# A change to a kernel

A Trainium2 kernel in Tile. Each change is traced through the code before it is run; then its result is given, and at the end why.

## The inputs

From the reference program:

~~~python
kernel_name = 'mk_recurrent_d2_jaxref_r8_4ca49e'
~~~

The reference program's inputs, by name, type and shape:

~~~text
L0_attn_x: float32 [2, 1024, 256]
L0_attn_W_Q: float32 [256, 256]
L0_attn_W_K: float32 [128, 256]
L0_attn_W_V: float32 [128, 256]
L0_attn_W_O: float32 [256, 256]
L0_ffn_lut: float32 [16]
L0_ffn_gate_idx: int32 [688, 256]
L0_ffn_up_idx: int32 [688, 256]
L0_ffn_down_idx: int32 [256, 688]
L1_attn_Wx: float32 [256, 256]
L1_attn_Ww: float32 [256, 256]
L1_attn_bw: float32 [256]
L1_attn_Wk: float32 [256, 256]
L1_attn_Wv: float32 [256, 256]
L1_attn_Wr: float32 [256, 256]
L1_attn_Wout: float32 [256, 256]
L1_attn_gamma: float32 [256]
L1_attn_beta: float32 [256]
L1_ffn_gate_w: float32 [8, 256]
L1_ffn_expert_gate: float32 [8, 176, 256]
L1_ffn_expert_up: float32 [8, 176, 256]
L1_ffn_expert_down: float32 [8, 256, 176]
L1_ffn_shared_gate: float32 [352, 256]
L1_ffn_shared_up: float32 [352, 256]
L1_ffn_shared_down: float32 [256, 352]
~~~

## The kernel

This version passes the check below. Parts that the changes do not touch are left out, as marked.

~~~python
import math
from contextlib import ExitStack
import numpy as np
import concourse.bass as bass
import concourse.tile as tile
from concourse import mybir
from concourse.bass import ts
from concourse._compat import with_exitstack
F32 = mybir.dt.float32
I32 = mybir.dt.int32
AF = mybir.ActivationFunctionType
ALU = mybir.AluOpType
AX = mybir.AxisListType
P = 128
B = 2
S = 1024
NT = B * S
NTC = NT // P
CPB = S // P
E = 256
KC = E // P
NBLK = NT // 512
BC = 512 // P
EPS = 1e-5
HD = 16
KV = 8
SLOT = 32
NQT = 4
HS = 24
INTER = 688
LUT = 16
F0 = [(i * P, min(P, INTER - i * P)) for i in range((INTER + P - 1) // P)]
NF0 = len(F0)
WLUT = 2 * KC * INTER + NF0 * E
NLEV = 7
HALF = P // 2
NH = 64
NE = 8
EI = 176
EH = EI // 2
SH_CH = 2 * EI
FS = [(i * P, min(P, SH_CH - i * P)) for i in range((SH_CH + P - 1) // P)]
NFS = len(FS)
NTILE = (2 * NT + NE * (P - 1)) // P
C_ID = 0
C_BEF = P
C_COL = 2 * P
C_TOK = 3 * P
C_TIL = C_TOK + NTC
# ... lines 50 to 53 left out
):
    with ExitStack() as st:
        att = st.enter_context(tc.tile_pool(name="att", bufs=1))
        att2 = st.enter_context(tc.tile_pool(name="att2", bufs=2))
        psum = bass.MemoryType.PSUM
        one = st.enter_context(tc.tile_pool(name="one", bufs=3, space=psum))
        ctxp = st.enter_context(tc.tile_pool(name="ctxp", bufs=1, space=psum))
        def bank(name):
            return one.tile([P, 512], F32, tag="one", name=name)
# ... lines 63 to 86 left out
        def stats(b, lo):
            mv = att.tile([P, BC, 2], F32, name=f"mv_a{b}_{lo}")
            for k in range(BC):
                bst = att2.tile([P, 6], F32, tag="bst", name=f"bst_a{b}_{lo + k}", bufs=4)
                nc.vector.bn_stats(bst, xs[:, b * CPB + lo + k, :])
                nc.vector.bn_aggr(mv[:, k, :], bst)
            rstd = att.tile([P, BC], F32, name=f"rstd_a{b}_{lo}")
            nc.scalar.activation(rstd, mv[:, :, 1], AF.Sqrt, bias=epst)
            nc.vector.reciprocal(rstd, rstd)
            for k in range(BC):
                mvs[b, lo + k] = mv[:, k, 0:1]
                rstds[b, lo + k] = rstd[:, k : k + 1]
# ... lines 99 to 161 left out
        LSTEP = WLUT // 8
        codes = {}
        def decode(piece, j):
            at = slice(piece * LSTEP, (piece + 1) * LSTEP)
            if j == 0:
                codes[piece] = att2.tile([P, LSTEP], I32, tag="idx", name=f"idx_{piece}")
                nc.sync.dma_start(codes[piece], idx_d[:, at])
            dst = wlut[:, at]
            if j:
                dst = att2.tile([P, LSTEP], F32, tag="pick", name=f"pick_{piece}_{j}", bufs=1)
            nc.gpsimd.tensor_scalar(
                dst, codes[piece], float(j), lut[:, j : j + 1], ALU.is_equal, ALU.mult
            )
            if j:
# ... lines 176 to 182 stand in the diff
            for c in range(BC):
                nc.tensor.transpose(ps[:, ts(c, P)], qns[b][:, T, BC * h + c], ident)
            qT = att2.tile([P, 512], F32, tag=tag, name=f"{tag}_{g}_{h}")
            nc.scalar.copy(qT, ps)
            qTs[tag, g, h] = qT
        def largest(n, pair, apart=False):
            g, u = divmod(n, 16)
            b, T = divmod(g, NQT)
            c, half = divmod(u, 2)
            if (g, c) not in tops:
                tops[g, c] = att2.tile([P, 2, 4], F32, tag="top", name=f"top_{g}_{c}", bufs=4)
# ... lines 194 to 196 left out
                ps = big.tile([P, 2, 512], F32, tag="big", name=f"mx_{n}_{pair}")
                banks = [ps[:, k, :] for k in range(2)]
            qT = qTs["qTa", g, c // BC]
            for k in range(2):
                i = 2 * pair + k
                at = slice(SLOT * i, SLOT * (i + 1))
# ... lines 203 to 237 left out
        def gather(n):
# ... lines 239 to 244 left out
            if k == 0:
                cxs[g, h] = ctxp.tile([P, 512], F32, tag="cx", name=f"cx_{g}_{h}")
# ... lines 247 to 259 left out
        def divide(g, h):
            b, T = divmod(g, NQT)
            if b not in ctxs:
                ctxs[b] = att.tile([P, CPB, E], F32, tag="ctx", name=f"ctx_{b}")
            ps = bank(f"ctp_{g}_{h}")
            ct = cts.pop((g, h))
            for c in range(BC):
                nc.tensor.transpose(ps[:, ts(c, P)], ct[:, ts(c, P)], ident)
            psv = ps.rearrange("p (c i d) -> p c i d", c=BC, i=4)
            rd = att2.tile([P, BC, 4, 1], F32, tag="rd", name=f"rd_{g}_{h}")
            nc.vector.reciprocal(rd, psv[:, :, :, HD : HD + 1])
            nc.vector.tensor_tensor(
                ctxs[b][:, ts(h, BC), ts(T, 4 * HD)].rearrange("p c (i d) -> p c i d", i=4),
                psv[:, :, :, 0:HD],
# ... lines 274 to 286 stand in the diff
                    po[:, 0:E], cT[:, kc, :], wo[:, kc, :], start=(kc == 0), stop=(kc == KC - 1)
                )
            nc.scalar.copy(s_sb[:, t, :], po[:, 0:E])
        stats(0, 0)
        for c in range(BC):
            norm(0, c)
        turn_x(0, 0)
        stats(0, BC)
# ... lines 295 to 310 left out
        fill, proj = [], []
# ... lines 312 to 323 left out
        def top(pair, apart=False):
# ... lines 325 to 331 left out
            "g01 w20 w21 m1 g31 w23 w22 m0 g11 w02 w33 m0 g20 w31 w00 m1 m1 w01 w30 w11 m1 w10"
            " w03 m0 w12 m0 w13 w32"
        ).split()
        PERIODS = UNITS // 4
        beside = None
# ... lines 337 to 343 stand in the diff
                elif op[0] == "m":
                    top(int(op[1]))
                elif op[0] == "g":
                    gather(4 * (r - int(op[2])) + int(op[1]))
                if op == "m1" and q == 15:
                    for _ in range(4):
                        if decodes:
# ... lines 351 to 359 stand in the diff
            if half < 2 * GROUPS:
# ... lines 361 to 374 stand in the diff
                if f:
                    f.pop(0)()
@with_exitstack
def two_layer_kernel(
    ctx: ExitStack,
    tc: tile.TileContext,
    x_d,
    wqkv_d,
    wo_d,
# ... lines 384 to 389 stand in the diff
    gate_d,
    wgu_d,
    wd_d,
    wgs_d,
    wds_d,
    cst_d,
    msk_d,
    out_d,
):
    nc = tc.nc
    ctx.enter_context(tc.manual_schedule())
    pers = ctx.enter_context(tc.tile_pool(name="pers", bufs=1))
    small = ctx.enter_context(tc.tile_pool(name="small", bufs=2))
    hbm = ctx.enter_context(tc.tile_pool(name="hbm", bufs=1, space=bass.MemoryType.DRAM))
    def bank2(name):
        return big.tile([P, 2, 512], F32, tag="big", name=name)
    def bank1(name):
        return acc.tile([P, 512], F32, tag="acc", name=name)
    xs = pers.tile([P, NTC, E], F32, name="xs")
# ... lines 409 to 413 left out
    ident = cst[:, C_ID : C_ID + P]
    before = cst[:, C_BEF : C_BEF + P]
    cols = cst[:, C_COL : C_COL + P]
    tokid = cst[:, C_TOK : C_TOK + NTC]
    firsts = cst[:, C_TIL : C_TIL + NTILE + 1]
# ... lines 419 to 421 left out
    xnT = pers.tile([P, KC, NT], F32, name="xnT")
    s_sb = pers.tile([P, NTC, E], F32, name="s_sb")
# ... lines 424 to 428 left out
        ps = bank2(name)
        for kc in range(KC):
# ... lines 431 to 433 left out
    def merge(*streams):
        order = sorted(
            ((k + 0.5) / len(st), i, k) for i, st in enumerate(streams) for k in range(len(st))
        )
        for _, i, k in order:
            streams[i][k]()
    big = ctx.enter_context(tc.tile_pool(name="big", bufs=2, space=bass.MemoryType.PSUM))
    ffw = ctx.enter_context(ExitStack())
    wpool = ffw.enter_context(tc.tile_pool(name="ffw", bufs=1, side="right"))
# ... lines 443 to 445 left out
    wd0 = wlut[:, 2 * KC * INTER :].rearrange("p (k f) -> p k f", k=NF0)
    hT0 = {}
    def gate_up0(n, f, which):
        if f == 0 and which == 0:
            hT0[n] = pool0[0].tile([P, NF0, 512], F32, tag="hT", name=f"h0_{n}")
        lo, sz = F0[f]
        if which == 0:
            hT0["ps"] = bank2(f"gu0_{n}_{f}")
        ps = hT0["ps"]
        w = (wg0, wu0)[which]
        for kc in range(KC):
            nc.tensor.matmul(
                ps[:sz, which, :],
                w[:, kc, lo : lo + sz],
                xnT[:, kc, ts(n, 512)],
                start=(kc == 0),
                stop=(kc == KC - 1),
            )
        if which == 1:
# ... lines 465 to 474 stand in the diff
            lambda n=n, f=f, w=w: gate_up0(n, f, w)
# ... lines 476 to 525 stand in the diff
            st = small.tile([P, 6], F32, tag="bst", name=f"bst_{name}_{k}", bufs=4)
            nc.vector.bn_stats(st, src)
            nc.vector.bn_aggr(mv[:, k, :], st)
        sd = small.tile([P, BC], F32, tag="sd", name=f"sd_{name}")
        nc.scalar.activation(sd, mv[:, :, 1], AF.Sqrt, bias=epst)
# ... lines 531 to 538 stand in the diff
            xn = small.tile([P, E], F32, tag="xn", name=f"xn1_{t}", bufs=4)
            normalize(xn, xs[:, t, :], mv[:, k, 0:1], rstd[:, k : k + 1])
            nc.sync.dma_start(xn_h[ts(t, P), :], xn)
            rows.append(xn)
        xrows[n] = rows
        mv2, _, rstd2 = stats(rows, f"c{n}")
        mean = moe.tile([P, BC], F32, name=f"mean2_{n}")
        nc.vector.tensor_tensor(mean, mv2[:, :, 0], sd, ALU.mult)
        nc.vector.tensor_tensor(mean, mean, mv[:, :, 0], ALU.add)
        scale = moe.tile([P, BC], F32, name=f"scale2_{n}")
        nc.vector.tensor_tensor(scale, rstd, rstd2, ALU.mult)
        means2[n], scales2[n] = mean, scale
    def turn1(n):
        ps = transpose_block(xrows.pop(n), f"x1Tp_{n}")
        nc.scalar.copy(xnT[:, :, ts(n, 512)], ps)
    def logits(n):
        ps = bank1(f"logits_{n}")
        psv = ps[:, 0 : BC * NE].rearrange("p (t e) -> p t e", e=NE)
        for k in range(BC):
            for kc in range(KC):
                nc.tensor.matmul(
                    psv[:, k, :],
                    xnT[:, kc, ts(n * BC + k, P)],
                    gate[:, kc, :],
                    start=(kc == 0),
                    stop=(kc == KC - 1),
                )
        nc.vector.tensor_copy(pl[:, ts(n, BC), :], psv)
# ... lines 567 to 601 stand in the diff
            for kc in range(KC):
                nc.tensor.matmul(
                    ps[:sz, which, :],
                    wgs[:, kc, which * SH_CH + lo : which * SH_CH + lo + sz],
                    xnT[:, kc, ts(n, 512)],
                    start=(kc == 0),
                    stop=(kc == KC - 1),
# ... lines 609 to 772 stand in the diff
        xg = mt.tile([P, E], F32, tag="xg", name=f"xg_{i}", bufs=3)
        nc.gpsimd.indirect_dma_start(
            out=xg[:],
            out_offset=None,
            in_=xn_h[:, :],
            in_offset=bass.IndirectOffsetOnAxis(ap=who[:, i : i + 1], axis=0),
        )
        tiles["x", i] = xg
    def turn_x(i):
        ps = bank1(f"xgT_{i}")
        xg = tiles.pop(("x", i))
        for kc in range(KC):
# ... lines 785 to 788 left out
    def gate_up(i):
        e = nc.tensor.value_load(what[0:1, i : i + 1], min_val=0, max_val=NE - 1)
        tiles["e", i] = e
        ps = bank1(f"gue_{i}")
        xT = tiles.pop(("xT", i))
        for kc in range(KC):
# ... lines 795 to 801 left out
        sg = mt.tile([P, EI], F32, tag="sge", name=f"sge_{i}")
        nc.scalar.activation(sg, ps[:, 0:EI], AF.Silu)
        nc.vector.tensor_tensor(sg, sg, ps[:, EI : 2 * EI], ALU.mult)
        tiles["h", i] = sg
    def turn_h(i):
        ps = bank1(f"hgT_{i}")
        h = tiles.pop(("h", i))
# ... lines 809 to 815 stand in the diff
        e, hT = tiles.pop(("e", i)), tiles.pop(("hT", i))
        for k in range(2):
            nc.tensor.matmul(
                ps[:, 0:E],
                hT[:, k, :],
                wd[:, k, bass.ds(e * E, E)],
# ... lines 822 to 827 left out
    def experts():
        steps = []
# ... lines 830 to 836 left out
        return steps
    def collect(t):
        for k in range(2):
            yk = mt.tile([P, E], F32, tag=f"yk{k}", name=f"yk_{t}_{k}", bufs=YB)
            nc.gpsimd.indirect_dma_start(
                out=yk[:],
                out_offset=None,
                in_=y_h[:, :],
# ... lines 845 to 891 stand in the diff
        rows = []
        for k in range(BC):
            t = n * BC + k
            x2 = small.tile([P, E], F32, tag="xn", name=f"x2_{t}", bufs=4)
            normalize(x2, xs[:, t, :], means2[n][:, k : k + 1], scales2[n][:, k : k + 1])
            rows.append(x2)
        B_[n, "rows"] = rows
    def turn2(n):
# ... lines 900 to 916 stand in the diff
                nc.tensor.matmul(
                    pp[:, m, :],
                    wt[:, kc, ts(m, P)],
                    B_[n, "x"][:, kc, :],
                    start=(kc == 0),
                    stop=(kc == KC - 1),
                )
        bufs = 2 if what_ == "k" else 1
        dst = rec.tile([P, KC, 512], F32, tag=f"{what_}T", name=f"{what_}T_{n}", bufs=bufs)
        if what_ == "a":
            for m in range(KC):
                nc.scalar.activation(
                    dst[:, m, :], pp[:, m, :], AF.Sigmoid, bias=nbw[:, m : m + 1], scale=-1.0
                )
        elif what_ == "r":
            nc.scalar.activation(dst, pp, AF.Sigmoid)
        else:
            nc.scalar.copy(dst, pp)
        B_[n, what_] = dst
    def values(n, k):
        if k == 0:
            B_[n, "v"] = rec2.tile([P, BC, E], F32, tag="v", name=f"v_{n}")
        pp = bank1(f"vp_{n}_{k}")
        ppv = pp.rearrange("p (k d) -> p k d", k=2)
        for k2 in range(2):
            for kc in range(KC):
# ... lines 943 to 949 stand in the diff
        nc.scalar.copy(B_[n, "v"][:, k : k + 2, :], ppv)
    def inputs(n):
        return (
            [lambda: rows2(n), lambda: turn2(n)]
            + [lambda q=q: project(n, q) for q in "ark"]
            + [lambda k=k: values(n, k) for k in range(0, BC, 2)]
        )
    def diagonal(n, m):
        if m == 0:
            for par in range(2):
                at = half(par)
                nc.vector.tensor_tensor(rd[at, par], B_[n, "r"][at], B_[n, "a"][at], ALU.mult)
        ps = bank2(f"dia_{n}_{m}")
        psv = ps.rearrange("p a (c s) -> p a c s", c=BC)
        for c in range(BC):
            for par in range(2):
                at = half(par)
# ... lines 967 to 979 left out
    def level(n, lev):
# ... lines 981 to 989 left out
        ps = bank2(f"lev_{n}_{lev}")
        psv = ps.rearrange("p h (c a s) -> p (h c) a s", c=BC, a=2)
# ... lines 992 to 1005 left out
        for par in range(2):
            nc.vector.tensor_tensor(
                rv[:, par, :, 1, :],
                rv[:, par, :, 1, :],
                dec[:, :, 0:1].to_broadcast([P, q, m]),
                ALU.mult,
            )
        nc.vector.tensor_tensor(
# ... lines 1014 to 1019 stand in the diff
            .rearrange("p (n s) -> p n s", s=m)
            .unsqueeze(1)
            .to_broadcast([P, 16, nb, m]),
            ps.rearrange("p h (q n s) -> p (h q) n s", n=nb, s=m),
# ... lines 1024 to 1062 left out
    def reads(n):
        v = B_[n, "v"]
        py = bank2(f"y_{n}")
        pyv = py.rearrange("p m (c s) -> p m c s", c=BC)
        for c in range(BC):
# ... lines 1068 to 1077 left out
            for m in range(KC):
                for par in range(2):
                    at = half(par)
# ... lines 1081 to 1087 left out
        yT = rec.tile([P, KC, 512], F32, tag="yT", name=f"yT_{n}")
        nc.scalar.copy(yT, py)
        B_[n, "y"] = yT
    def result(n, k):
        po = bank1(f"s1_{n}_{k}")
        pov = po.rearrange("p (k d) -> p k d", k=2)
        for k2 in range(2):
            for m in range(KC):
# ... lines 1096 to 1102 stand in the diff
        nc.scalar.copy(s_sb[:, n * BC + k : n * BC + k + 2, :], pov)
    def recur(n):
        return (
            [lambda m=m: diagonal(n, m) for m in range(KC)]
            + [lambda lev=lev: level(n, lev) for lev in range(NLEV)]
# ... lines 1108 to 1144 stand in the diff
def _qkv_rows():
    q = np.empty((2, 2 * KV, 8), np.int64)
    k = np.empty((2, KV, 8), np.int64)
    for half in range(2):
        for dd in range(8):
            d = 8 * half + dd
            for hs in range(2 * KV):
                T, i = divmod(hs, 4)
# ... lines 1153 to 1158 left out
def _constants():
    f = np.float32
    pos = np.arange(S, dtype=f)
# ... lines 1162 to 1171 left out
    msk = np.zeros((P, NLEV, HALF), np.int32)
# ... lines 1173 to 1177 left out
def _arrays(i):
# ... lines 1179 to 1185 left out
    wo = _chunks(i["L0_attn_W_O"][:, rows].T, KC)
    down0 = np.zeros((NF0 * P, E), i["L0_ffn_down_idx"].dtype)
    down0[:INTER] = i["L0_ffn_down_idx"].T
    idx = np.concatenate(
        [
            _chunks(i["L0_ffn_gate_idx"].T, KC).reshape(P, -1),
            _chunks(i["L0_ffn_up_idx"].T, KC).reshape(P, -1),
            _chunks(down0, NF0).reshape(P, -1),
# ... lines 1194 to 1202 stand in the diff
    ds = np.zeros((NFS * P, E), np.float32)
    ds[:SH_CH] = i["L1_ffn_shared_down"].T
    down = i["L1_ffn_expert_down"].reshape(NE, E, 2, EH).transpose(3, 2, 0, 1)
    rope, cst, msk = _constants()
    arrays = {
        "x": i["L0_attn_x"].reshape(NT, E),
        "wqkv": _chunks(wqkv, KC),
        "wo": wo,
# ... lines 1211 to 1216 stand in the diff
        "gate": _chunks(i["L1_ffn_gate_w"].T, KC),
        "wgu": _chunks(gu.reshape(NE * 2 * EI, E).T, KC),
        "wd": down.reshape(EH, 2, NE * E),
        "wgs": _chunks(gs.T, KC),
        "wds": _chunks(ds, NFS),
        "cst": cst,
        "msk": msk,
    }
    return {f"in_{n}": np.ascontiguousarray(a) for n, a in arrays.items()}
def kernel(**inputs):
# ... lines 1227 to 1230 left out
    args = [
        nc.dram_tensor(n, a.shape, mybir.dt.from_np(a.dtype), kind="ExternalInput").ap()
# ... lines 1233 to 1239 left out
~~~

## The check

Each version is built for the chip and then run in the instruction-level simulator with its race detector on. The run must end, and the outputs must be finite and agree with the reference within bounds. A version can fail by a data race, a semaphore race, a deadlock, NaN or inf, wrong values, a read of memory that it has not written, or a refusal by the build. The simulator fills memory that was never written with NaN and refuses most reads of bytes that still belong to an earlier tile. Tile gives a tile its slot at its first write; tiles of one tag take their slots in the order in which the code first writes them, while other ready work may be reordered; a deadlock over slots is found when the kernel is built. The race detector takes semaphore waits and drains, with what follows from them, as order. Queue order serves between TensorE's matmuls and transposes, except in the row-tile case below; on another engine it does not order a compute instruction's write after an earlier compute instruction's read, whatever the distance. It also counts as data races, when nothing orders them, two engines on one PSUM bank and 32-partition quadrant, reads included; two matmuls from different row tiles of one tiling mode into one bank and quadrant; and two Pool instructions in which different Q7 cores both read or both write the same 16 partitions, the cores being counted from each operand's start partition. A wait on an engine's compute instruction covers its earlier compute instructions. Most reads of SBUF or PSUM bytes last written under another tensor's name are refused, padding included.

## Change 1, to the kernel above

~~~diff
--- before.py
+++ after.py
@@ -176,7 +176,12 @@
                 nc.gpsimd.tensor_tensor(wlut[:, at], wlut[:, at], dst, ALU.add)
         GROUPS = B * NQT
         UNITS = 16 * GROUPS
-        qTs, tops, es, cxs, cts, ctxs = {}, {}, {}, {}, {}, {}
+        qTs, tops, es, cxs, cts, ctxs, cTs = {}, {}, {}, {}, {}, {}, {}
+        def projections(b):
+            return [lambda: turn_c(b, 0)] + [
+                lambda c=c: (turn_c(b, c + 1) if c + 1 < CPB else None, project(b, c))
+                for c in range(CPB)
+            ]
         def turn_q(g, h, tag):
             b, T = divmod(g, NQT)
             ps = bank(f"{tag}p_{g}_{h}")
@@ -274,13 +279,17 @@
                 rd.to_broadcast([P, BC, 4, HD]),
                 ALU.mult,
             )
-        def project(b, c):
+        def turn_c(b, c):
             t = b * CPB + c
             ps = bank(f"cTp_{t}")
             for kc in range(KC):
                 nc.tensor.transpose(ps[:, ts(kc, P)], ctxs[b][:, c, ts(kc, P)], ident)
             cT = att2.tile([P, KC, P], F32, tag="cT", name=f"cT_{t}")
             nc.scalar.copy(cT, ps[:, 0:E].rearrange("p (k s) -> p k s", k=KC))
+            cTs[t] = cT
+        def project(b, c):
+            t = b * CPB + c
+            cT = cTs.pop(t)
             po = bank(f"so_{t}")
             for kc in range(KC):
                 nc.tensor.matmul(
@@ -337,7 +346,7 @@
         for r in range(PERIODS + 1):
             last = r == PERIODS
             if not ahead[1] and beside is None:
-                beside = tail()
+                beside = tail(bank)
             for q, op in enumerate(ORDER):
                 if op[0] == "w" and not last:
                     weigh(4 * r + int(op[1]), int(op[2]))
@@ -351,9 +360,8 @@
                             decode(*decodes.pop(0))
                     if fill:
                         fill.pop(0)()
-                    for f in proj[:2]:
-                        f()
-                    del proj[:2]
+                    if proj:
+                        proj.pop(0)()
                 if beside and q in (2, 6, 11, 15, 20, 24):
                     beside.pop(0)()
             half = (r + 1) // 2 if r % 2 else (r + 4) // 2
@@ -361,14 +369,13 @@
                 turn_q(half // 2, half % 2, "qTb" if r % 2 else "qTa")
             if fill:
                 fill.pop(0)()
-            for f in proj[:2]:
-                f()
-            del proj[:2]
+            if proj:
+                proj.pop(0)()
             if r >= 2 and r % 2 == 0:
                 g, h = divmod(r // 2 - 1, 2)
                 divide(g, h)
                 if h == 1 and g % NQT == NQT - 1:
-                    proj += [lambda b=g // NQT, c=c: project(b, c) for c in range(CPB)]
+                    proj += projections(g // NQT)
         assert not (fill or decodes)
         while proj or beside:
             for f in (proj, beside):
@@ -384,6 +391,7 @@
     rope_d,
     lut_d,
     idx_d,
+    fold_d,
     w1_d,
     gb_d,
     bw_d,
@@ -465,10 +473,26 @@
             sg = pool0[0].tile([P, 512], F32, tag="sg", name=f"sg0_{n}_{f}")
             nc.scalar.activation(sg[:sz], ps[:sz, 0, :], AF.Silu)
             nc.vector.tensor_tensor(hT0[n][:sz, f, :], sg[:sz], ps[:sz, 1, :], ALU.mult)
+    def down0(n, k, bank):
+        t = n * BC + k
+        po = bank(f"d0_{t}")
+        for f, (lo, sz) in enumerate(F0):
+            nc.tensor.matmul(
+                po[:, 0:E],
+                hT0[n][:sz, f, ts(k, P)],
+                wd0[:sz, f, :],
+                start=(f == 0),
+                stop=(f == NF0 - 1),
+            )
+        g = pool0[0].tile([P, E], F32, tag="g", name=f"g0_{t}")
+        nc.scalar.activation(g, po[:, 0:E], AF.Silu)
+        sgt = pool0[0].tile([P, E], F32, tag="sgt", name=f"sgt0_{t}")
+        nc.gpsimd.tensor_tensor(sgt, s_sb[:, t, :], g, ALU.mult)
+        nc.gpsimd.tensor_tensor(xs[:, t, :], xs[:, t, :], sgt, ALU.add)
     EARLY = 2
     pool0 = []
     seq0 = ExitStack()
-    def tail():
+    def tail(bank):
         seq0.close()
         pool0.append(ffw.enter_context(tc.tile_pool(name="ff0", bufs=2, side="right")))
         return [
@@ -476,50 +500,34 @@
             for n in range(EARLY)
             for f in range(NF0)
             for w in range(2)
-        ]
+        ] + [lambda n=n, k=k: down0(n, k, bank) for n in range(EARLY) for k in range(BC)]
     b0 = seq0.enter_context(tc.tile_pool(name="b0", bufs=1, side="right"))
     attention(
         nc, tc, big, b0, small, xs, xnT, s_sb, wlut, ident, epst, wqkv_d, rope_d, lut_d, idx_d, wo_d, tail
     )
     acc = ctx.enter_context(tc.tile_pool(name="acc", bufs=4, space=bass.MemoryType.PSUM))
     moe = ctx.enter_context(tc.tile_pool(name="moe", bufs=1))
+    w1 = moe.tile([P, KC, 4, E], F32, name="w1")
+    nc.sync.dma_start(w1, w1_d)
+    gb = moe.tile([P, 2, KC], F32, name="gb")
+    nc.sync.dma_start(gb, gb_d)
+    bw = moe.tile([P, KC], F32, name="bw")
+    nc.sync.dma_start(bw, bw_d)
     gate = moe.tile([P, KC, NE], F32, name="gate")
     nc.sync.dma_start(gate, gate_d)
-    wgs = moe.tile([P, KC, 2 * SH_CH], F32, name="wgs")
-    nc.sync.dma_start(wgs, wgs_d)
+    msk = moe.tile([P, NLEV, HALF], I32, name="msk")
+    nc.sync.dma_start(msk, msk_d)
     wds = moe.tile([P, NFS, E], F32, name="wds")
     nc.sync.dma_start(wds, wds_d)
-    wgu = moe.tile([P, KC, NE * 2 * EI], F32, name="wgu")
-    nc.sync.dma_start(wgu, wgu_d)
-    wd = moe.tile([EH, 2, NE * E], F32, name="wd")
-    nc.sync.dma_start(wd, wd_d)
-    gb = moe.tile([P, 2, KC], F32, name="gb")
-    nc.sync.dma_start(gb, gb_d)
-    w1 = moe.tile([P, KC, 6, E], F32, name="w1")
-    nc.sync.dma_start(w1, w1_d)
-    bw = moe.tile([P, KC], F32, name="bw")
-    nc.sync.dma_start(bw, bw_d)
-    msk = moe.tile([P, NLEV, HALF], I32, name="msk")
-    nc.sync.dma_start(msk, msk_d)
     pl = moe.tile([P, NTC, NE], F32, name="lg")
-    ff0 = pool0[0]
+    rec = ctx.enter_context(tc.tile_pool(name="rec", bufs=1))
+    rec2 = ctx.enter_context(tc.tile_pool(name="rec2", bufs=2))
+    keep = ctx.enter_context(tc.tile_pool(name="keep", bufs=1))
+    rtp = ctx.enter_context(ExitStack())
+    shp = rtp.enter_context(tc.tile_pool(name="shp", bufs=1))
+    wgs = shp.tile([P, KC, 2 * SH_CH], F32, name="wgs")
+    nc.sync.dma_start(wgs, wgs_d)
     xrows, means2, scales2 = {}, {}, {}
-    def down0(n, k):
-        t = n * BC + k
-        po = bank1(f"d0_{t}")
-        for f, (lo, sz) in enumerate(F0):
-            nc.tensor.matmul(
-                po[:, 0:E],
-                hT0[n][:sz, f, ts(k, P)],
-                wd0[:sz, f, :],
-                start=(f == 0),
-                stop=(f == NF0 - 1),
-            )
-        g = ff0.tile([P, E], F32, tag="g", name=f"g0_{t}")
-        nc.scalar.activation(g, po[:, 0:E], AF.Silu)
-        sgt = ff0.tile([P, E], F32, tag="sgt", name=f"sgt0_{t}")
-        nc.gpsimd.tensor_tensor(sgt, s_sb[:, t, :], g, ALU.mult)
-        nc.gpsimd.tensor_tensor(xs[:, t, :], xs[:, t, :], sgt, ALU.add)
     def stats(rows, name):
         mv = small.tile([P, BC, 2], F32, tag="mv", name=f"mv_{name}")
         for k, src in enumerate(rows):
@@ -531,8 +539,11 @@
         rstd = small.tile([P, BC], F32, tag="rstd", name=f"rstd_{name}")
         nc.vector.reciprocal(rstd, sd)
         return mv, sd, rstd
+    first = {}
+    def measure1(n):
+        first[n] = stats([xs[:, n * BC + k, :] for k in range(BC)], f"b{n}")
     def norm1(n):
-        mv, sd, rstd = stats([xs[:, n * BC + k, :] for k in range(BC)], f"b{n}")
+        mv, sd, rstd = first.pop(n)
         rows = []
         for k in range(BC):
             t = n * BC + k
@@ -567,35 +578,13 @@
     def pair0(n, f):
         gate_up0(n, f, 0)
         gate_up0(n, f, 1)
-    for n in range(NBLK):
-        for k in range(BC):
-            down0(n, k)
-        if n + 1 < NBLK:
-            more = [lambda f=f: pair0(n + 2, f) for f in range(NF0)] if n + 2 < NBLK else []
-            norm1(n)
-            for f, step in enumerate(more):
-                step()
-                if f == 2:
-                    turn1(n)
-                if f == 3:
-                    logits(n)
-            if not more:
-                turn1(n)
-                logits(n)
-    norm1(NBLK - 1)
-    ffw.close()
-    rec = ctx.enter_context(tc.tile_pool(name="rec", bufs=1))
-    rec2 = ctx.enter_context(tc.tile_pool(name="rec2", bufs=2))
-    keep = ctx.enter_context(tc.tile_pool(name="keep", bufs=1))
-    shp = ctx.enter_context(tc.tile_pool(name="shp", bufs=1))
-    hS = {}
-    def total(t):
-        n, k = divmod(t, BC)
-        lo = n * 512 + k % 2 * E
-        return xnT[:, k // 2, lo : lo + E]
+    hS = keep.tile([P, 2, 512], F32, name="hS")
+    hS2 = keep.tile([FS[2][1], NBLK, 512], F32, name="hS2")
+    def middle(n, f):
+        if f == 2:
+            return hS2[:, n, :]
+        return xnT[:, f, ts(n - 1, 512)] if n else hS[:, f, :]
     def gate_up_s(n, f):
-        if f == 0:
-            hS[n] = shp.tile([P, NFS, 512], F32, tag="hS", name=f"hS_{n}")
         lo, sz = FS[f]
         ps = bank2(f"gus_{n}_{f}")
         for which in range(2):
@@ -609,164 +598,162 @@
                 )
         sg = shp.tile([P, 512], F32, tag="sgs", name=f"sgs_{n}_{f}")
         nc.scalar.activation(sg[:sz], ps[:sz, 0, :], AF.Silu)
-        nc.vector.tensor_tensor(hS[n][:sz, f, :], sg[:sz], ps[:sz, 1, :], ALU.mult)
-    def down_s(n, k):
-        po = bank1(f"ds_{n}_{k}")
-        for k2 in range(2):
-            for f, (lo, sz) in enumerate(FS):
-                nc.tensor.matmul(
-                    po[:, ts(k2, E)],
-                    hS[n][:sz, f, ts(k + k2, P)],
-                    wds[:sz, f, :],
-                    start=(f == 0),
-                    stop=(f == NFS - 1),
-                )
-        nc.scalar.copy(xnT[:, k // 2, ts(n, 512)], po)
-    def shared(n):
-        return [lambda f=f: gate_up_s(n, f) for f in range(NFS)] + [
-            lambda k=k: down_s(n, k) for k in range(0, BC, 2)
-        ]
-    rtp = ctx.enter_context(ExitStack())
-    rt_pool = rtp.enter_context(tc.tile_pool(name="route", bufs=1))
-    rt_two = rtp.enter_context(tc.tile_pool(name="route2", bufs=2))
+        nc.vector.tensor_tensor(middle(n, f)[:sz], sg[:sz], ps[:sz, 1, :], ALU.mult)
     RS = [P, NTC, NE]
-    def wide(ap):
-        return ap.unsqueeze(2).to_broadcast(RS)
-    def rt(name, shape=RS):
-        return rt_pool.tile(shape, F32, name=name)
     wts = keep.tile([P, 2, NTC], F32, name="wts")
     places = keep.tile([P, NTC, 2], I32, name="places")
     who = keep.tile([P, NTILE], I32, name="who")
     what = keep.tile([P, NTILE], I32, name="what")
     prow = prio.unsqueeze(1).to_broadcast(RS)
-    mx, sm, pr = rt("mx", [P, NTC]), rt("sm", [P, NTC]), rt("pr")
-    eq, left = rt("eq"), rt("left")
-    tops = [rt(f"top{k}", [P, NTC]) for k in range(2)]
-    hots = [rt(f"hot{k}") for k in range(2)]
-    both, all1 = rt("both"), rt("all1", [P, P])
-    pad0, pad1 = rt("pad0", [P, 8 + NTC, NE]), rt("pad1", [P, 8 + NTC, NE])
-    begun = rt("begun", [P, NE, NTC])
-    ends = [rt(f"ends{k}", [P, 4 + NE]) for k in range(2)]
-    nt, base = rt("nt", [P, NE]), rt("base")
-    pos, slot = rt("pos", [P, NTC, 2]), rt("slot", [P, NTC, 2])
-    past, owner = rt("past", [P, 2 * NTC, NTILE + 1]), rt("owner", [P, NTILE, NE])
-    inside, from_ = rt("inside", [P, 2 * NTC, NTILE]), rt("from", [P, NTILE])
-    def route_probs():
-        nc.gpsimd.memset(all1, 1.0)
-        nc.gpsimd.memset(pad0, 0.0)
-        nc.gpsimd.memset(pad1, 0.0)
-        for k in range(2):
-            nc.gpsimd.memset(ends[k], 0.0)
-        nc.vector.tensor_reduce(mx, pl, AX.X, ALU.max)
-        nc.vector.tensor_tensor(pl, pl, wide(mx), ALU.subtract)
-        nc.scalar.activation(pl, pl, AF.Exp)
-        nc.vector.tensor_reduce(sm, pl, AX.X, ALU.add)
-        nc.vector.reciprocal(sm, sm)
-        nc.vector.tensor_tensor(pr, pl, wide(sm), ALU.mult)
-    def route_top(k):
-        src = left if k else pr
-        first = rt(f"first{k}", [P, NTC])
-        nc.vector.tensor_reduce(tops[k], src, AX.X, ALU.max)
-        nc.vector.tensor_tensor(eq, src, wide(tops[k]), ALU.is_equal)
-        nc.vector.tensor_tensor(eq, eq, prow, ALU.mult)
-        nc.vector.tensor_reduce(first, eq, AX.X, ALU.max)
-        nc.vector.tensor_tensor(hots[k], eq, wide(first), ALU.is_equal)
-        if k == 0:
-            nc.vector.scalar_tensor_tensor(left, hots[k], -2.0, pr, ALU.mult, ALU.add)
-        else:
-            nc.vector.tensor_tensor(both, hots[0], hots[1], ALU.add)
-    def route_weights():
-        den = rt("den", [P, NTC])
-        nc.vector.tensor_tensor(den, tops[0], tops[1], ALU.add)
-        nc.vector.tensor_scalar(den, den, 1e-20, None, ALU.add)
-        nc.vector.reciprocal(den, den)
-        for k in range(2):
-            nc.vector.tensor_tensor(wts[:, k, :], tops[k], den, ALU.mult)
-    def route_rank():
-        flat = both.rearrange("p c e -> p (c e)")
-        ps = bank1("rank")
-        nc.tensor.matmul(ps[:, 0:P], before, flat, start=True, stop=True)
-        nc.tensor.matmul(ps[:, P : 2 * P], all1, flat, start=True, stop=True)
-        psv = ps[:, 0 : 2 * P].rearrange("p (a c e) -> p a c e", a=2, e=NE)
-        nc.vector.tensor_copy(pad0[:, 8:, :], psv[:, 1])
-        src, dst = pad0, pad1
+    def wide(ap):
+        return ap.unsqueeze(2).to_broadcast(RS)
+    def route():
+        rt_pool = rtp.enter_context(tc.tile_pool(name="route", bufs=1))
+        rt_two = rtp.enter_context(tc.tile_pool(name="route2", bufs=2))
+        ops = []
+        def rt(name, shape=RS):
+            return rt_pool.tile(shape, F32, name=name)
+        def do(f, *args):
+            ops.append(lambda: f(*args))
+        v = nc.vector
+        mx, sm, pr = rt("mx", [P, NTC]), rt("sm", [P, NTC]), rt("pr")
+        eq, left = rt("eq"), rt("left")
+        tops = [rt(f"top{k}", [P, NTC]) for k in range(2)]
+        firsts_ = [rt(f"first{k}", [P, NTC]) for k in range(2)]
+        hots = [rt(f"hot{k}") for k in range(2)]
+        both, all1 = rt("both"), rt("all1", [P, P])
+        pads = [rt(f"pad{k}", [P, 8 + NTC, NE]) for k in range(2)]
+        begun = eq.rearrange("p c e -> p (c e)").rearrange("p (e c) -> p e c", e=NE)
+        ends = [rt(f"ends{k}", [P, 4 + NE]) for k in range(2)]
+        nt, base, den = rt("nt", [P, NE]), left, rt("den", [P, NTC])
+        pos, slot = rt("pos", [P, NTC, 2]), rt("slot", [P, NTC, 2])
+        past = rt("past", [P, 2 * NTC, NTILE + 1])
+        owner = past.rearrange("p c t -> p (c t)")[:, 0 : NTILE * NE].rearrange(
+            "p (t e) -> p t e", e=NE
+        )
+        inside, from_ = rt("inside", [P, 2 * NTC, NTILE]), rt("from", [P, NTILE])
+        for a, value in [(all1, 1.0)] + [(a, 0.0) for a in pads + ends]:
+            nc.gpsimd.memset(a, value)
+        do(v.tensor_reduce, mx, pl, AX.X, ALU.max)
+        do(v.tensor_tensor, pl, pl, wide(mx), ALU.subtract)
+        do(nc.scalar.activation, pl, pl, AF.Exp)
+        do(v.tensor_reduce, sm, pl, AX.X, ALU.add)
+        do(v.reciprocal, sm, sm)
+        do(v.tensor_tensor, pr, pl, wide(sm), ALU.mult)
+        for k, src in enumerate((pr, left)):
+            do(v.tensor_reduce, tops[k], src, AX.X, ALU.max)
+            do(v.tensor_tensor, eq, src, wide(tops[k]), ALU.is_equal)
+            do(v.tensor_tensor, eq, eq, prow, ALU.mult)
+            do(v.tensor_reduce, firsts_[k], eq, AX.X, ALU.max)
+            do(v.tensor_tensor, hots[k], eq, wide(firsts_[k]), ALU.is_equal)
+            if k == 0:
+                do(v.scalar_tensor_tensor, left, hots[k], -2.0, pr, ALU.mult, ALU.add)
+        do(v.tensor_tensor, both, hots[0], hots[1], ALU.add)
+        psv = {}
+        def rank():
+            flat = both.rearrange("p c e -> p (c e)")
+            ps = bank1("rank")
+            nc.tensor.matmul(ps[:, 0:P], before, flat, start=True, stop=True)
+            nc.tensor.matmul(ps[:, P : 2 * P], all1, flat, start=True, stop=True)
+            psv[0] = ps[:, 0 : 2 * P].rearrange("p (a c e) -> p a c e", a=2, e=NE)
+        do(rank)
+        do(lambda: v.tensor_copy(pads[0][:, 8:, :], psv[0][:, 1]))
+        src, dst = pads
         for step in (1, 2, 4, 8):
-            nc.vector.tensor_tensor(
-                dst[:, 8:, :], src[:, 8:, :], src[:, 8 - step : 8 + NTC - step, :], ALU.add
+            do(
+                v.tensor_tensor,
+                dst[:, 8:, :],
+                src[:, 8:, :],
+                src[:, 8 - step : 8 + NTC - step, :],
+                ALU.add,
             )
             src, dst = dst, src
-        nc.vector.tensor_tensor(
+        do(
+            v.tensor_tensor,
             begun,
             src[:, 8 + NTC - 1, :].unsqueeze(2).to_broadcast([P, NE, NTC]),
             firsts[:, 0:NTC].unsqueeze(1).to_broadcast([P, NE, NTC]),
             ALU.is_gt,
         )
-        nc.vector.tensor_reduce(nt, begun, AX.X, ALU.add)
-        nc.vector.tensor_scalar(ends[0][:, 4:], nt, float(P), None, ALU.mult)
+        do(v.tensor_reduce, nt, begun, AX.X, ALU.add)
+        do(v.tensor_scalar, ends[0][:, 4:], nt, float(P), None, ALU.mult)
         e0, e1 = ends
         for step in (1, 2, 4):
-            nc.vector.tensor_tensor(
-                e1[:, 4:], e0[:, 4:], e0[:, 4 - step : 4 + NE - step], ALU.add
-            )
+            do(v.tensor_tensor, e1[:, 4:], e0[:, 4:], e0[:, 4 - step : 4 + NE - step], ALU.add)
             e0, e1 = e1, e0
-        nc.vector.tensor_tensor(base, src[:, 7 : 7 + NTC, :], psv[:, 0], ALU.add)
-        nc.vector.tensor_tensor(
-            base, base, e0[:, 3 : 3 + NE].unsqueeze(1).to_broadcast(RS), ALU.add
+        do(lambda: v.tensor_tensor(base, src[:, 7 : 7 + NTC, :], psv[0][:, 0], ALU.add))
+        do(
+            v.tensor_tensor,
+            base,
+            base,
+            e0[:, 3 : 3 + NE].unsqueeze(1).to_broadcast(RS),
+            ALU.add,
         )
         for k in range(2):
-            nc.vector.tensor_tensor(eq, hots[k], base, ALU.mult)
-            nc.vector.tensor_reduce(pos[:, :, k], eq, AX.X, ALU.add)
-        nc.vector.tensor_copy(places, pos)
-        nc.vector.tensor_tensor(
+            do(v.tensor_tensor, eq, hots[k], base, ALU.mult)
+            do(v.tensor_reduce, pos[:, :, k], eq, AX.X, ALU.add)
+        flat = pos.rearrange("p c k -> p (c k)")
+        shape = [P, 2 * NTC, NTILE + 1]
+        do(
+            v.tensor_tensor,
+            past,
+            flat.unsqueeze(2).to_broadcast(shape),
+            firsts.unsqueeze(1).to_broadcast(shape),
+            ALU.is_ge,
+        )
+        do(v.tensor_reduce, slot.rearrange("p c k -> p (c k)"), past, AX.X, ALU.add)
+        do(v.tensor_scalar, slot, slot, -1.0, -float(P), ALU.add, ALU.mult)
+        do(v.tensor_tensor, slot, slot, pos, ALU.add)
+        do(v.tensor_tensor, inside, past[:, :, 0:NTILE], past[:, :, 1 : NTILE + 1], ALU.subtract)
+        do(
+            v.tensor_tensor,
+            inside.rearrange("p (c k) t -> p c (k t)", k=2),
+            inside.rearrange("p (c k) t -> p c (k t)", k=2),
+            tokid.unsqueeze(2).to_broadcast([P, NTC, 2 * NTILE]),
+            ALU.mult,
+        )
+        at, whop = {}, []
+        def match(c):
+            at[c] = rt_two.tile([P, 2, P], F32, tag="at", name=f"at_{c}")
+            v.tensor_tensor(
+                at[c],
+                slot[:, c, :].unsqueeze(2).to_broadcast([P, 2, P]),
+                cols.unsqueeze(1).to_broadcast([P, 2, P]),
+                ALU.is_equal,
+            )
+        def ids(c):
+            if c == 0:
+                whop.append(bank1("who"))
+            for k in range(2):
+                nc.tensor.matmul(
+                    whop[0][:, 0:NTILE],
+                    at[c][:, k, :],
+                    inside[:, 2 * c + k, :],
+                    start=(c == 0 and k == 0),
+                    stop=(c == NTC - 1 and k == 1),
+                )
+        for c in range(NTC + 1):
+            if c < NTC:
+                do(match, c)
+            if c:
+                do(ids, c - 1)
+        do(lambda: v.tensor_copy(who, whop[0][:, 0:NTILE]))
+        do(
+            v.tensor_tensor,
             owner,
             firsts[:, 0:NTILE].unsqueeze(2).to_broadcast([P, NTILE, NE]),
             e0[:, 4:].unsqueeze(1).to_broadcast([P, NTILE, NE]),
             ALU.is_ge,
         )
-        nc.vector.tensor_reduce(from_, owner, AX.X, ALU.add)
-        nc.vector.tensor_scalar(what, from_, float(NE - 1), None, ALU.min)
-    def route_tiles():
-        flat = pos.rearrange("p c k -> p (c k)")
-        shape = [P, 2 * NTC, NTILE + 1]
-        nc.vector.tensor_tensor(
-            past,
-            flat.unsqueeze(2).to_broadcast(shape),
-            firsts.unsqueeze(1).to_broadcast(shape),
-            ALU.is_ge,
-        )
-        nc.vector.tensor_reduce(slot.rearrange("p c k -> p (c k)"), past, AX.X, ALU.add)
-        nc.vector.tensor_scalar(slot, slot, -1.0, -float(P), ALU.add, ALU.mult)
-        nc.vector.tensor_tensor(slot, slot, pos, ALU.add)
-        nc.vector.tensor_tensor(
-            inside, past[:, :, 0:NTILE], past[:, :, 1 : NTILE + 1], ALU.subtract
-        )
-        nc.vector.tensor_tensor(
-            inside.rearrange("p (c k) t -> p c (k t)", k=2),
-            inside.rearrange("p (c k) t -> p c (k t)", k=2),
-            tokid.unsqueeze(2).to_broadcast([P, NTC, 2 * NTILE]),
-            ALU.mult,
-        )
-    whop = []
-    def route_ids(c):
-        if c == 0:
-            whop.append(bank1("who"))
-        at = rt_two.tile([P, 2, P], F32, tag="at", name=f"at_{c}", bufs=3)
-        nc.vector.tensor_tensor(
-            at,
-            slot[:, c, :].unsqueeze(2).to_broadcast([P, 2, P]),
-            cols.unsqueeze(1).to_broadcast([P, 2, P]),
-            ALU.is_equal,
-        )
+        do(v.tensor_reduce, from_, owner, AX.X, ALU.add)
+        do(v.tensor_scalar, what, from_, float(NE - 1), None, ALU.min)
+        do(v.tensor_copy, places, pos)
+        do(v.tensor_tensor, den, tops[0], tops[1], ALU.add)
+        do(v.tensor_scalar, den, den, 1e-20, None, ALU.add)
+        do(v.reciprocal, den, den)
         for k in range(2):
-            nc.tensor.matmul(
-                whop[0][:, 0:NTILE],
-                at[:, k, :],
-                inside[:, 2 * c + k, :],
-                start=(c == 0 and k == 0),
-                stop=(c == NTC - 1 and k == 1),
-            )
-        if c == NTC - 1:
-            nc.vector.tensor_copy(who, whop[0][:, 0:NTILE])
+            do(v.tensor_tensor, wts[:, k, :], tops[k], den, ALU.mult)
+        return ops
     tiles = {}
     YB = 4
     def fetch(i):
@@ -809,7 +796,7 @@
         for k in range(2):
             nc.tensor.transpose(ps[:EH, ts(k, P)], h[:, ts(k, EH)], ident)
         hT = mt.tile([EH, 2, P], F32, tag="hTe", name=f"hTe_{i}")
-        nc.vector.tensor_copy(hT, ps[:EH, 0 : 2 * P].rearrange("p (k s) -> p k s", k=2))
+        nc.scalar.copy(hT, ps[:EH, 0 : 2 * P].rearrange("p (k s) -> p k s", k=2))
         tiles["hT", i] = hT
     def down(i):
         ps = bank1(f"dne_{i}")
@@ -845,47 +832,65 @@
                 in_offset=bass.IndirectOffsetOnAxis(ap=places[:, t, k : k + 1], axis=0),
             )
             tiles["y", t, k] = yk
+    def weights(t):
+        dg = mt.tile([P, 2, P], F32, tag="dg", name=f"dg_{t}")
+        for k in range(2):
+            nc.scalar.activation(dg[:, k, :], ident, AF.Copy, scale=wts[:, k, t : t + 1])
+        tiles["dg", t] = dg
     def combine(t):
-        g = total(t)
+        n, c = divmod(t, BC)
+        po = bank1(f"sum_{t}")
+        for f, (lo, sz) in enumerate(FS):
+            nc.tensor.matmul(
+                po[:, 0:E],
+                middle(n, f)[:sz, ts(c, P)],
+                wds[:sz, f, :],
+                start=(f == 0),
+                stop=False,
+            )
+        dg = tiles.pop(("dg", t))
         for k in range(2):
-            nc.vector.scalar_tensor_tensor(
-                g, tiles.pop(("y", t, k)), wts[:, k, t : t + 1], g, ALU.mult, ALU.add
-            )
-        nc.scalar.activation(g, g, AF.Silu)
+            nc.tensor.matmul(
+                po[:, 0:E], dg[:, k, :], tiles.pop(("y", t, k)), start=False, stop=(k == 1)
+            )
+        g = mt.tile([P, E], F32, tag="g", name=f"g1_{t}")
+        nc.scalar.activation(g, po[:, 0:E], AF.Silu)
         o = mt.tile([P, E], F32, tag="o", name=f"o_{t}")
         nc.vector.tensor_tensor(o, s_sb[:, t, :], g, ALU.mult)
         nc.vector.tensor_tensor(o, o, xs[:, t, :], ALU.add)
         nc.sync.dma_start(out_d[ts(t, P), :], o)
-    def combines(lo, hi):
-        steps = [lambda: collect(0), lambda: collect(1)] if lo == 0 else []
-        for t in range(lo, hi):
+    def combines():
+        steps = [lambda t=t: (collect(t), weights(t)) for t in range(2)]
+        for t in range(NTC):
             if t + 2 < NTC:
-                steps.append(lambda t=t: collect(t + 2))
+                steps.append(lambda t=t: (collect(t + 2), weights(t + 2)))
             steps.append(lambda t=t: combine(t))
         return steps
     nbw = rec.tile([P, KC], F32, name="nbw")
     wxw = rec.tile([P, KC, E], F32, name="wxw")
     zero = rec.tile([P, KC, NH], F32, name="zero")
     rd = rec.tile([P, 2, KC, 512], F32, name="rd")
+    fold = rd.rearrange("p a r s -> p (a r s)").rearrange("p (k f d) -> p k f d", k=KC, d=E)
+    nc.sync.dma_start(fold[:, :, 0:2, :], fold_d)
     w = rec.tile([P, BC, KC, 2, P], F32, name="w")
     B_ = {}
     last = {}
     def rec_setup():
         nc.vector.tensor_scalar(nbw, bw, -1.0, None, ALU.mult)
         nc.vector.memset(zero, 0.0)
-        nc.gpsimd.memset(rd, 0.0)
         ps = bank1("wxwp")
         psv = ps.rearrange("p (k d) -> p k d", k=KC)
         for kc in range(KC):
             for k in range(KC):
                 nc.tensor.matmul(
                     psv[:, kc, :],
-                    w1[:, k, 0, ts(kc, P)],
-                    w1[:, k, 4, :],
+                    fold[:, k, 0, ts(kc, P)],
+                    fold[:, k, 1, :],
                     start=(k == 0),
                     stop=(k == KC - 1),
                 )
         nc.scalar.copy(wxw, psv)
+        nc.gpsimd.memset(rd, 0.0)
     def half(par):
         return slice(64 * par, 64 * (par + 1))
     def rows2(n):
@@ -900,17 +905,16 @@
         ps = transpose_block(B_.pop((n, "rows")), f"x2Tp_{n}")
         x2T = rec.tile([P, KC, 512], F32, tag="x2T", name=f"x2T_{n}")
         for kc in range(KC):
-            nc.vector.tensor_scalar(
+            nc.scalar.activation(
                 x2T[:, kc, :],
                 ps[:, kc, :],
-                gb[:, 0, kc : kc + 1],
-                gb[:, 1, kc : kc + 1],
-                ALU.mult,
-                ALU.add,
+                AF.Identity,
+                bias=gb[:, 1, kc : kc + 1],
+                scale=gb[:, 0, kc : kc + 1],
             )
         B_[n, "x"] = x2T
     def project(n, what_):
-        wt = {"a": wxw, "r": w1[:, :, 1, :], "k": w1[:, :, 2, :]}[what_]
+        wt = {"a": wxw, "r": w1[:, :, 0, :], "k": w1[:, :, 1, :]}[what_]
         pp = bank2(f"{what_}p_{n}")
         for m in range(KC):
             for kc in range(KC):
@@ -943,7 +947,7 @@
                 nc.tensor.matmul(
                     ppv[:, k2, :],
                     B_[n, "x"][:, kc, ts(k + k2, P)],
-                    w1[:, kc, 3, :],
+                    w1[:, kc, 2, :],
                     start=(kc == 0),
                     stop=(kc == KC - 1),
                 )
@@ -1014,6 +1018,16 @@
             kv[:, :, 0, :], kv[:, :, 0, :], dec[:, :, 1:2].to_broadcast([P, q, m]), ALU.mult
         )
         nb = HALF // m
+        if nb <= 2:
+            for j in range(nb):
+                at = slice(2 * m * j, 2 * m * j + m)
+                nc.scalar.copy(
+                    w[at].rearrange("p c r a s -> p (c r a) s")[
+                        :, :, 2 * m * j + m : 2 * m * (j + 1)
+                    ],
+                    ps[at].rearrange("p h (q n s) -> p (h q) n s", n=nb, s=m)[:, :, j, :],
+                )
+            return
         nc.vector.copy_predicated(
             w.rearrange("p c r a (n h s) -> p (c r a) n h s", h=2, s=m)[:, :, :, 1, :],
             msk[:, lev, :]
@@ -1096,7 +1110,7 @@
                 nc.tensor.matmul(
                     pov[:, k2, :],
                     B_[n, "y"][:, m, ts(k + k2, P)],
-                    w1[:, m, 5, :],
+                    w1[:, m, 3, :],
                     start=(m == 0),
                     stop=(m == KC - 1),
                 )
@@ -1108,37 +1122,55 @@
             + [lambda: turn_k(n), lambda: states(n), lambda: reads(n)]
             + [lambda k=k: result(n, k) for k in range(0, BC, 2)]
         )
-    steps = shared(0) + shared(1)
-    steps.pop(0)()
-    steps.pop(0)()
+    def pair0(n, f):
+        gate_up0(n, f, 0)
+        gate_up0(n, f, 1)
+    def second(n):
+        return [lambda k=k: down0(n, k, bank1) for k in range(BC)]
+    def firsts1(n):
+        return [
+            lambda: measure1(n),
+            lambda: norm1(n),
+            lambda: turn1(n),
+            lambda: logits(n),
+        ]
+    main = [lambda f=f: pair0(2, f) for f in range(NF0)] + second(2)
+    main += [lambda f=f: pair0(3, f) for f in range(NF0)] + second(3)
+    early = firsts1(0)
+    early[2:2] = [rec_setup]
+    early += firsts1(1)[:2] + inputs(0)[:2] + firsts1(1)[2:] + inputs(0)[2:]
+    blk, third = recur(0), firsts1(2)
+    early += blk[:4]
+    for k in range(4):
+        early += [third[k], blk[4 + k]]
+    early += blk[8:9]
+    rest = blk[9:]
+    merge(main, early)
+    measure1(NBLK - 1)
+    rest.pop(0)()
+    norm1(NBLK - 1)
+    ffw.close()
+    late = ctx.enter_context(tc.tile_pool(name="late", bufs=1, side="right"))
+    wgu = late.tile([P, KC, NE * 2 * EI], F32, name="wgu")
+    nc.sync.dma_start(wgu, wgu_d)
+    wd = late.tile([EH, 2, NE * E], F32, name="wd")
+    nc.sync.dma_start(wd, wd_d)
+    gus = [lambda n=n, f=f: gate_up_s(n, f) for n in range(NBLK) for f in range(NFS)]
+    rest.pop(0)()
+    gus.pop(0)()
     turn1(NBLK - 1)
-    steps.pop(0)()
+    rest.pop(0)()
+    gus.pop(0)()
     logits(NBLK - 1)
-    rec_setup()
-    ids = [lambda c=c: route_ids(c) for c in range(NTC)]
-    merge(
-        [
-            route_probs,
-            lambda: route_top(0),
-            lambda: route_top(1),
-            route_weights,
-            route_rank,
-            route_tiles,
-        ],
-        steps,
-    )
-    merge(ids, inputs(0))
+    merge(route(), gus[:3] + rest + gus[3:] + inputs(1))
     rtp.close()
     mt = ctx.enter_context(tc.tile_pool(name="mt", bufs=2))
     ex = experts()
-    third = (len(ex) + 2) // 3
-    for n in range(NBLK):
-        beside = ex[n * third : (n + 1) * third]
-        if n + 1 < NBLK:
-            merge(recur(n), beside, inputs(n + 1))
-        else:
-            merge(recur(n), shared(2) + shared(3), combines(0, 2 * BC))
-    for step in combines(2 * BC, NTC):
+    cuts = [0, len(ex) * 3 // 10, len(ex) * 6 // 10, len(ex)]
+    for n in range(1, NBLK):
+        beside = ex[cuts[n - 1] : cuts[n]]
+        merge(recur(n), beside, inputs(n + 1) if n + 1 < NBLK else [])
+    for step in combines():
         step()
 def _chunks(w, n):
     return np.ascontiguousarray(w.reshape((n, P) + w.shape[1:]).swapaxes(0, 1))
@@ -1194,9 +1226,8 @@
         ],
         axis=1,
     )
-    w1 = np.stack(
-        [i["L1_attn_Wx"].T] + [i[f"L1_attn_{n}"] for n in ("Wr", "Wk", "Wv", "Ww", "Wout")], axis=1
-    )
+    fold = np.stack([i["L1_attn_Wx"].T, i["L1_attn_Ww"]], axis=1)
+    w1 = np.stack([i[f"L1_attn_{n}"] for n in ("Wr", "Wk", "Wv", "Wout")], axis=1)
     gb = np.stack([i["L1_attn_gamma"].reshape(KC, P).T, i["L1_attn_beta"].reshape(KC, P).T], 1)
     gu = np.stack([i["L1_ffn_expert_gate"], i["L1_ffn_expert_up"]], axis=1)
     gs = np.concatenate([i["L1_ffn_shared_gate"], i["L1_ffn_shared_up"]], axis=0)
@@ -1211,6 +1242,7 @@
         "rope": rope,
         "lut": np.broadcast_to(i["L0_ffn_lut"][None, :], (P, LUT)),
         "idx": idx,
+        "fold": _chunks(fold, KC),
         "w1": _chunks(w1, KC),
         "gb": gb,
         "bw": i["L1_attn_bw"].reshape(KC, P).T,
~~~

### Trace

1. Hunks in order.
- Attention: `project` is split into `turn_c` and `project`, with `cTs`; tags `cT` (att2, 2 slots) and `one` (3 banks).
- Loop: one `proj` entry is popped where two were; `tail(bank)`.
- `down0` moves up and takes a bank function; `tail` gains 8 `down0` steps.
- Pools: `w1` loses two matrices; `rec`, `rec2`, `keep`, `shp` open while `ffw` is open; `wgu`, `wd` go to a right-side pool `late`.
- `norm1` is split into `measure1` and `norm1`.
- Shared FFN: `hS`, `hS2` and `xnT` hold middles; `down_s` merges into `combine`.
- Routing becomes a list of ops, with aliases `begun`, `base`, `owner`.
- `hTe` copy, `x2T` and `weights` run on ScalarE; tag `dg`.
- `fold` is a view of `rd`.
- `level`: for `nb <= 2`, ScalarE block copies.
- The final order of all layer-1 steps is rewritten; host arrays follow.

2. `turn_c`/`project`. Steps for b=0: turn_c(0); then (turn_c(1), project(0)); (turn_c(2), project(1)); and so on. `cT_2` needs the slot of `cT_0`, whose reader `project(0)` was traced one step earlier. Two slots suffice. Nine steps are appended at r=16 (`r // 2 - 1` = 7, g=3, h=1) and popped at two a period, so b=0 is done by r=21.

3. Does `down0` in the tail read `s_sb` or `wd0` too early? `beside` gives 6 steps a period, and 24 `gate_up0` steps come first, so four periods. The definition of `ahead` is left out. With the loop ending at r=32, a start at r=29 or later would put `down0` after the loop and after `assert not (fill or decodes)`. Blocks 0 and 1 are t=0..7, projected by r=21. Nothing printed contradicts this; the start itself is unseen.

4. `fold`. `rd` is 2*2*512 = 2048 elements, viewed as k=2, f=4, d=256. The DMA fills f=0..1, and `rec_setup` reads f=0 and f=1 only, then does `nc.gpsimd.memset(rd, 0.0)`. These are the same tensor's bytes, so Tile tracks the write after read. `_chunks(fold, KC)` has shape [P,2,2,256], which matches. The `w1` indices 0,1,2,3 are Wr, Wk, Wv, Wout, as the readers use them.

5. `level`. m=32: nb=2, rows 0:32 to columns 32:64 and rows 64:96 to columns 96:128. m=64: rows 0:64 to columns 64:128. The outer 16 matches on both sides (BC*KC*2, and 2 halves by 8). Start partitions are 0 and 64. The fill of `msk` is left out; this is the natural first-half-to-second-half block.

6. `middle`. gate_up_s(1,0) writes `xnT[:, 0, ts(0,512)]` after gate_up_s(0,0..2) have read block 0; the n-major order of `gus` keeps that through n=3. `hS2` is 96 rows, equal to `FS[2][1]`.

7. Routing aliases. `left` is dead when `base` is written; `eq` is dead when `begun` is written and is reused after `nt`; `past` is dead after `inside`. `owner` uses 39*8 = 312 of 1280 elements. Does `who` hold an `acc` bank too long? Of 84 ops, ids(0) is number 44 (0.53) and the final copy is number 74 (0.89). The other list has 19 steps: results at 0.18 and 0.24, values at 0.92 and 0.97. No other `bank1` falls in between.

8. `dg` has 2 slots, yet `weights(2)` precedes `combine(0)`. `dg_2` on ScalarE waits for the matmuls of `combine(0)`. Those need `dg_0`, the gathered rows and an `acc` bank, none of which depends on ScalarE work after `weights(2)`. It is a delay without a cycle.

9. The order in `early`, by hand. `firsts1(0)` with `rec_setup` inserted: measure1(0), norm1(0), rec_setup, turn1(0), logits(0). Then `early += firsts1(1)[:2] + inputs(0)[:2] + firsts1(1)[2:] + inputs(0)[2:]`: measure1(1), norm1(1), rows2(0), turn2(0), turn1(1), logits(1), project a, and so on. `merge` keeps the order within each list.

10. Which slots do those hold? `norm1(1)` writes four tiles: `xn = small.tile([P, E], F32, tag="xn", name=f"xn1_{t}", bufs=4)`, t=4..7, filling all four slots. `xrows[n] = rows` keeps them for `turn1(1)`: `transpose_block(xrows.pop(n), ...)`. Next `rows2(0)` asks for `x2 = small.tile([P, E], F32, tag="xn", name=f"x2_{t}", bufs=4)`: same pool, same tag. `x2_0` therefore needs the slot of `xn1_4`, which is free only after the transposes of turn1(1).

11. Can turn1(1) run ahead of turn2(0), as ready work? Both go through `transpose_block`. The printed body of that helper has `ps = bank2(name)`, which is tag "big", 2 slots. `x2Tp_0` precedes `x1Tp_1` in the code, and tiles of one tag are first written in code order. So the first transpose into `x1Tp_1` must follow the first into `x2Tp_0`. That first one reads `B_[0, "rows"]`, an x2 row in `xn`. The x2 rows wait for `xn1_4` and its fellows, which wait for turn1(1). The loop closes: x2_0, turn1(1), x1Tp_1, x2Tp_0, x2 rows, x2_0. If TensorE simply keeps code order under `manual_schedule`, the same cycle arises.

12. Might another step free the slots? `main` supplies pair0 and `down0`, which touch `big`, `acc` and ff0 tags, never `xn`. In the version before, `norm1(NBLK - 1)` was followed by turn1(NBLK - 1) before `inputs(0)`, so the two users of `xn` did not overlap.

13. Remaining places. `norm1(2)` in `third` comes after turn2(0). measure1(2) falls at 20.5/29 = 0.71, after the last down0(2) at 9.5/20 = 0.475. turn1(2) at 0.84 follows pair0(2). After the merge, norm1(3) and turn1(3) precede `inputs(1)`. The SBUF total cannot be formed, because tiles of `states` and of attention are left out.

14. Weighing. The `xn`/`big` cycle of steps 10 and 11 holds on every order that the slot rule allows, and it needs no unseen line beyond the helper whose body is partly printed. The space question is only possible. The forecast is a deadlock over slots, to be found when the kernel is built.

Verdict before the run: it deadlocks (chance of passing: 6 in 100).

### Result

The version deadlocked.

~~~text
DeadlockException: Deadlock detected!
Tile ctx_1_3317 (needed by I-3325, InstTensorTensor from kernel.py::276) is waiting for a slot of tag 'ctx' of pool 'att' (bufs=1); all of that tag's slots are held by ctx_0_916.
Tile mx_87_0_3371 (needed by I-3372, InstMatmult from kernel.py::208) is waiting for a slot of tag 'big' of pool 'big' (bufs=2); all of that tag's slots are held by mx_86_0_3355, mx_86_1_3339.
If the tiles on a line above must be live at the same time, raise bufs= for their tag or give some of them another tag.
  line 1268, in kernel: with tile.TileContext(nc) as tc:
~~~

## Trying a fix

`ctx_1` waits for the one `ctx` slot, held by `ctx_0`. `projections(0)` is queued at r=16, after that period's pops. With one entry a pop, two in r=17 and two in r=18 trace `turn_c(0, 0)` to `turn_c(0, 3)`; then `divide(4, 0)` writes `ctx_1`, while `turn_c(0, 4)` to `turn_c(0, 7)`, readers of `ctx_0`, come later. VectorE stalls there; the `mx_87_0`/`mx_86` line of tag `big` likely follows. The single `proj.pop(0)()` set it off: eight entries must precede that `divide`. Two entries at each pop give eight; a second `ctx` slot would cost 8 KiB a partition. The `xn` cycle of steps 10 and 11 is the same slip, a reader traced too late, still hidden: here `turn1(1)` is moved before `rows2(0)`.

~~~diff
--- before.py
+++ after.py
@@ -361,6 +361,7 @@
                     if fill:
                         fill.pop(0)()
-                    if proj:
-                        proj.pop(0)()
+                    for f in proj[:2]:
+                        f()
+                    del proj[:2]
                 if beside and q in (2, 6, 11, 15, 20, 24):
                     beside.pop(0)()
@@ -370,6 +371,7 @@
             if fill:
                 fill.pop(0)()
-            if proj:
-                proj.pop(0)()
+            for f in proj[:2]:
+                f()
+            del proj[:2]
             if r >= 2 and r % 2 == 0:
                 g, h = divmod(r // 2 - 1, 2)
@@ -1139,5 +1141,5 @@
     early = firsts1(0)
     early[2:2] = [rec_setup]
-    early += firsts1(1)[:2] + inputs(0)[:2] + firsts1(1)[2:] + inputs(0)[2:]
+    early += firsts1(1)[:3] + inputs(0)[:2] + firsts1(1)[3:] + inputs(0)[2:]
     blk, third = recur(0), firsts1(2)
     early += blk[:4]
~~~

Eight entries now run before `divide(4, 0)`, the eighth being `turn_c(0, 7)`, so every reader of `ctx_0` precedes `ctx_1`. The `cT` slots still alternate correctly. `turn1(1)` empties `xn` before `x2_0`, and block 1 of `xnT` has no reader left from `gate_up0`. What remains is what the deadlock hid in the left-out bodies of layer 1. A pass is likelier than not. Chance of passing: 77 in 100.

The patched version passed the check.

The run confirms that with both edits the build finds no slot deadlock and the check passes; the patched version was not run on a chip. The patch cures the fault. It gives up one part of the change, the single entry at each pop; the split into `turn_c` and `project` stays. By the same count, four single pops a period before that `divide` should also serve; this was not run. The move of `turn1(1)` was not tested alone, so its need is not proven.

## Why change 1 failed

The deciding rule is that a tile of a tag with one slot gets that slot only after the last reader of the tile before it. The message names that slot: `ctx`, `bufs=1`, held by `ctx_0`.

A late reader alone would only delay the write. Here it cannot run. After `divide(4, 0)`, the `m` entries of `ORDER` at q=3, 7 and 11 match `mx_86_1`, `mx_86_0` and `mx_87_0` of the message, and `turn_c(0, 4)` is traced only at q=15. The `big` slots are held by the first two, so the third blocks TensorE before `turn_c(0, 4)`. That the readers of those two tiles wait on VectorE behind the write of `ctx_1` is likely; their lines are left out.

Before the change, each of the two places in a period ran two `project` calls, and each call held its own transposes of `ctxs[b]`. Four at r=17 and four at r=18 made all eight, just before the next batch's first `divide`.

The reordered line in `early` rests on the same rule with four slots of tag `xn`. No run shows whether that cycle would have stopped the build.

On a chip. The build stops while the instructions are being ordered, so no program exists and nothing reaches a chip.

The trace in hindsight. The trace reached deadlock by another cause: it blamed tag `xn`, while the message names `ctx` and `big`.

Step 2 counted "popped at two a period, so b=0 is done by r=21", which recounts correctly, but looked only at the two `cT` slots. It never set r=21 against `divide(4, 0)` at r=18 and the single `ctx` slot. That omission decided the miss.

The counts in steps 7 and 13 hold when numbered from 0. Step 3's start of the tail rests on left-out lines. Step 11 takes `ps = bank2(name)` for the body of `transpose_block`, whose header is left out, so that link is likely and not shown.

The `xn` cycle of steps 10 to 12 is not settled by the runs: the first build stopped earlier, and the patched version removes the cycle together with the `ctx` fault.

To carry over. When a change slows the rate at which queued steps are popped, find every pooled tile that those steps read, and count by hand whether its last reader is issued before the step that first writes the tile which needs its slot: the next one of that tag with one slot, with n slots one that is first written while all n are held. Where the reader comes later, ask whether it can still run while that write waits: if it can, there is only a delay; if it waits behind the write, through a queue or another tag, the build deadlocks.
